# A change to a kernel

A Trainium2 kernel in raw Bass. Each change is traced through the code before it is run; then its result is given, and at the end why.

## The inputs

From the reference program:

~~~python
kernel_name = 'mk_xattn_ffn_d2_seqx_r2_c4c0eb'
~~~

The reference program's inputs, by name, type and shape:

~~~text
x: float32 [8, 512, 512]
ctx_768: float32 [8, 77, 384]
mask_1x1xSxS2_bk0: bool [1, 1, 512, 77]
mask_BxS2_bf1: bool [8, 77]
L0_xattn_ln_gamma: float32 [512]
L0_xattn_ln_beta: float32 [512]
L0_xattn_Wq: float32 [512, 1024]
L0_xattn_Wkv: float32 [384, 2048]
L0_xattn_Wo: float32 [1024, 512]
L0_xattn_bo: float32 [512]
L0_ffn_fast_b: float32 [16, 16]
L0_ffn_w_fc: float32 [2048, 512]
L0_ffn_w_proj: float32 [512, 2048]
L0_ffn_u: float32 [2048, 16]
L0_ffn_v: float32 [16, 512]
L0_ffn_gate: float32 []
L1_xattn_Wq: float32 [512, 512]
L1_xattn_Wk: float32 [384, 512]
L1_xattn_Wv: float32 [384, 512]
L1_xattn_Wo: float32 [512, 512]
L1_ffn_w1: float32 [2048, 512]
L1_ffn_conv_w: float32 [2048, 1, 3]
L1_ffn_conv_b: float32 [2048]
L1_ffn_w2: float32 [512, 2048]
~~~

## The kernel

This version passes the check below. Parts that the changes do not touch are left out, as marked.

~~~python
from contextlib import ExitStack
import concourse.bass as bass
from concourse import mybir
ALU = mybir.AluOpType
ACT = mybir.ActivationFunctionType
AX_X = mybir.AxisListType.X
F32 = mybir.dt.float32
F16 = mybir.dt.float16
BF16 = mybir.dt.bfloat16
U8 = mybir.dt.uint8
RMAX = bass.bass_isa.ReduceOp.max
RADD = bass.bass_isa.ReduceOp.add
P = 128
NSEQ, SEQ, DM = 8, 512, 512
NT = SEQ // P
KC = DM // P
NKEY, DCTX = 77, 384
CC = DCTX // P
NH = 16
HID = 2048
# ... lines 21 to 23 left out
TINY = 1e-30
MASKED = -1e30
ROUND = 12582912.0
# ... lines 27 to 29 left out
START = 1
ENGINES = ("sync", "gpsimd", "scalar", "vector", "tensor")
class Plan:
    def __init__(self, counter, name, lead, body, last, after=None):
# ... lines 34 to 37 left out
        self.base = after.total if after else {g: 0 for g in groups}
# ... lines 39 to 43 left out
    def before(self, part, b, product):
        names = [n for n, _ in self.lists[part]]
        at = names.index(product)
# ... lines 47 to 59 left out
class Space:
    def __init__(self, tensor, nbytes):
        self.tensor, self.nbytes, self.at = tensor, nbytes, 0
    def cut(self, shape, dtype, parts=P):
        n = 1
        for s in shape:
            n *= s
        width = 4 if dtype == F32 else (1 if dtype == U8 else 2)
        size = (n * width + 31) // 32 * 32
        v = self.tensor[0:parts, self.at // 2:(self.at + (n * width + 1) // 2 * 2) // 2]
        self.at += size
        assert self.at <= self.nbytes, (self.at, self.nbytes)
        if dtype != F16:
            v = v.bitcast(dtype)
        names = [chr(ord("a") + i) for i in range(len(shape))]
        if len(shape) > 1:
            v = v.rearrange(f"p ({' '.join(names)}) -> p {' '.join(names)}", **dict(zip(names[1:], shape[1:])))
        return v
def program(nc, d, out):
    ctx = ExitStack()
    with ctx:
        def sem(name):
            return ctx.enter_context(nc.semaphore(name))
        counters = []
        def counter(name):
            counters.append(sem(name))
            return counters[-1]
        W_BYTES, WORK_BYTES, TAIL0 = 57344, 95744, 3712
        x_sb = ctx.enter_context(nc.sbuf_tensor("x_sb", [P, NSEQ * NT, DM], F32))
        w_mem = ctx.enter_context(nc.sbuf_tensor("w_mem", [P, W_BYTES // 2], F16))
        work_mem = ctx.enter_context(nc.sbuf_tensor("work_mem", [P, WORK_BYTES // 2], F16))
        ctxT = ctx.enter_context(nc.sbuf_tensor("ctxT", [P, 2, CC, NSEQ * NKEY], F16))
        id16 = ctx.enter_context(nc.sbuf_tensor("id16", [P, P], F16))
        id32 = ctx.enter_context(nc.sbuf_tensor("id32", [P, P], F32))
# ... lines 94 to 96 left out
        consts = ctx.enter_context(nc.sbuf_tensor("consts", [P, 96], F32))
        cwb = ctx.enter_context(nc.sbuf_tensor("cwb", [P, 4 * MH], F32))
        psum = ctx.enter_context(nc.psum_tensor("psum", [P, 8, 512], F32))
        id_zero, id_done = sem("id_zero"), sem("id_done")
        amax_ctx = consts[:, 0:1]
        parts = {e: [] for e in ENGINES}
        def work():
            return Space(work_mem, WORK_BYTES)
        def weights():
            return Space(w_mem, W_BYTES)
        def bank16(i, n=1):
# ... lines 108 to 123 stand in the diff
                pool.memset(zero4[:], 0.0)
                pool.memset(epsilon[:], EPS)
                for m in (id16, id32):
                    pool.memset(m[:], 0.0).then_inc(id_zero, 1)
                pool.wait_ge(id_zero, 2)
# ... lines 129 to 197 stand in the diff
            def scalar(act):
                act.wait_ge(recs, 1)
                for i, (raw, w, _, _) in enumerate(mats):
                    act.activation(flat(w[:, 0]), flat(raw), ACT.Copy, scale=rec[:, i:i + 1]).then_inc(hi, 1)
            def vector(dve):
                steps = [0]
                def step(ins):
# ... lines 205 to 240 stand in the diff
                step(dve.tensor_tensor(sc_out, sc_out, top[:, i_o:i_o + 1], ALU.mult))
                dve.wait_ge(recs, 1)
                step(dve.tensor_scalar(qbias, qbias, rec[:, 0:1], None, ALU.mult))
                for i, (raw, w, _, _) in enumerate(mats):
                    dve.wait_ge(hi, i + 1)
# ... lines 246 to 252 stand in the diff
            with eng.Fori(0, NSEQ - 1) as b:
                body("body", b)
            body("last", NSEQ - 1)
# ... lines 256 to 260 left out
        norm_sems = [counter(f"norm_{n}") for n in ("stats", "meanvar", "rstd_step", "rstd", "xn")]
        norm_counts = {"sequences": 0, "steps": 0, "rstds": 0, "offsets": 0}
        class Norm:
            def __init__(self, space, double, tiles=NT, on_act=False):
# ... lines 265 to 282 left out
                self.stats_done, self.mv_done, self.rstd_steps, self.rstd_done, self.xn_done = norm_sems
            def statistics(self, dve, b):
                c = b + self.seqs
                for t in range(NT):
                    dve.bn_stats(self.stats[:, t, :], x_sb[:, b * NT + t, :]).then_inc(self.stats_done, 1)
                dve.wait_ge(self.stats_done, START + c * NT + NT)
                dve.memset(self.holder, 0.0)
                for t in range(NT):
                    dve.bn_aggr(self.mv[:, t, :], self.stats[:, t, :]).then_inc(self.mv_done, 1)
            def rstds(self, pool, b):
                c, n = b + self.seqs, 0
                rstds = self.rstds0 + b * self.per_rstds
                def step(ins):
                    nonlocal n
                    n += 1
                    ins.then_inc(self.rstd_steps, 1)
                    pool.wait_ge(self.rstd_steps, START + self.steps0 + b * self.per_steps + n)
                pool.wait_ge(self.mv_done, START + c * NT + NT)
                var = self.mv[:, :, 1]
                step(pool.tensor_tensor(self.t1, var, epsilon[:], ALU.add))
                if not self.double:
                    pool.tensor_tensor(self.rstd, self.t1, neghalf[:], ALU.pow).then_inc(self.rstd_done, 1)
                    if self.on_act:
                        self.offsets(pool, b)
                    return
                step(pool.tensor_tensor(self.t2, self.t1, neghalf[:], ALU.pow))
                step(pool.tensor_tensor(self.t1, self.t2, self.t2, ALU.mult))
                step(pool.tensor_tensor(self.t1, self.t1, var, ALU.mult))
                step(pool.tensor_tensor(self.t1, self.t1, epsilon[:], ALU.add))
                pool.tensor_tensor(self.t1, self.t1, neghalf[:], ALU.pow).then_inc(self.rstd_done, 1)
                pool.wait_ge(self.rstd_done, START + rstds + 1)
                pool.tensor_tensor(self.rstd, self.t1, self.t2, ALU.mult).then_inc(self.rstd_done, 1)
                if self.on_act:
                    self.offsets(pool, b)
# ... lines 317 to 323 left out
            def normalise(self, eng, b, t):
                if self.on_act:
                    eng.wait_ge(offset_steps, 2 * (b + self.seqs0) + 2)
                    eng.activation(self.xn[:, t % self.tiles, :], x_sb[:, b * NT + t, :], ACT.Identity,
                                   bias=self.offset[:, t:t + 1], scale=self.rstd[:, t:t + 1]).then_inc(self.xn_done, 1)
                    return
                self.wait_rstd(eng, b)
                eng.tensor_scalar(self.xn[:, t % self.tiles, :], x_sb[:, b * NT + t, :], self.mv[:, t, 0:1],
                                  self.rstd[:, t:t + 1], ALU.subtract, ALU.mult).then_inc(self.xn_done, 1)
# ... lines 333 to 337 left out
        offset_steps = sem("norm_offsets")
# ... lines 339 to 341 left out
        att_sems = {n: sem(f"att_{n}") for n in ATT}
# ... lines 343 to 347 left out
        def attention(L, D, w, mask):
            INNER = NH * D
            OC = INNER // P
            HPG = P // D
            GPB = 4 // HPG
            NU = 2 * NT
            OW = D if L == 0 else D + 1
            CPU = OC // 2
            s = work()
# ... lines 357 to 362 stand in the diff
            eT = s.cut([2, 2, 8, P], F16)
            mx, rinv, esum = (s.cut([2, 8], F32) for _ in range(3))
            o = s.cut([2, 4, P], F32)
            oT = s.cut([2, 2, OC, P], F16)
# ... lines 367 to 373 stand in the diff
            NK, NV = OC // 4, INNER // 512
            if L == 0:
                before_t = {0: ["wo"], 1: ["x2"], 2: ["wo"], 3: ["q1"], 4: ["wo"], 5: ["q3"], 6: ["wo"], 7: ["q6"]}
                after_t = {0: ["o", "x0"], 1: ["o", "x3"], 2: ["o"], 3: ["o", "q2"], 4: ["o"], 5: ["o", "q4"],
                           6: ["o", "q5"], 7: ["o", "q7"]}
                after_pv = {0: ["x1"], 1: ["q0"], 2: ["v0"], 4: ["k0"], 6: ["k1"], 7: ["v1"]}
            else:
                before_t = {0: ["wo"], 1: ["x2"], 2: ["wo"], 3: ["q0"], 4: ["wo"], 5: ["q1"], 6: ["wo"], 7: ["q3"]}
# ... lines 382 to 388 stand in the diff
                    if 0 <= at - back < NSEQ * NU:
                        made.append((kind, (at - back) // NU, (at - back) % NU))
                def fillers(names):
# ... lines 392 to 423 left out
            def tensor(pe):
# ... lines 425 to 465 left out
                def scores(b, u):
                    g0 = U0 + b * NU + u
# ... lines 468 to 480 left out
                def turn_e(b, u):
                    g0 = U0 + b * NU + u
# ... lines 483 to 488 left out
                def values(b, u):
                    g0 = U0 + b * NU + u
# ... lines 491 to 493 left out
                    pe.wait_ge(t_free, g0 + 1)
# ... lines 495 to 516 left out
                            n += 1
                    last.then_inc(f_full, 1)
                for it in turns:
# ... lines 520 to 525 stand in the diff
                                turn_e(b, i)
                            elif kind == "PV":
# ... lines 528 to 540 left out
            def scalar(act):
                def item_hi(p):
                    kind, b, i = p
                    act.wait_ge(f_full, item[p] + 1)
                    got = psum[:, bank(p), :]
# ... lines 546 to 560 left out
                    else:
                        t, j0 = (i // 2, 4 * (i % 2)) if L == 0 else (i, 0)
                        last = act.activation(oT[:, t % 2, 0, j0:j0 + 4, :], got.rearrange("p (j n) -> p j n", j=4),
                                              ACT.Copy)
                    last.then_inc(f_hi, 1)
                    if kind == "x" and i < NT - 2:
# ... lines 567 to 572 stand in the diff
                    g0 = U0 + b * NU + u
# ... lines 574 to 587 stand in the diff
                                for q_ in made:
                                    if q_[0] == "S":
                                        exponentials(q_[1], q_[2])
                        if n == 7 and it + 2 < NSEQ:
# ... lines 592 to 601 stand in the diff
                    m = mask[:, u // 2, :] if L == 0 else mask[:, b, :]
                    dve.wait_ge(s_full, g0 + 1)
                    dve.tensor_tensor(e[:, i].rearrange("p (a h) k -> p a h k", a=2),
                                      psum[:, 0:2, 0:4 * NKEY].rearrange("p a (h k) -> p a h k", h=4),
                                      m.unsqueeze(1).unsqueeze(1).to_broadcast([P, 2, 4, NKEY]),
                                      ALU.add).then_inc(s_free, 1)
                    dve.wait_ge(s_free, g0 + 1)
                    dve.tensor_reduce(mx[:, i], e[:, i], AX_X, ALU.max).then_inc(smax, 1)
                def sum_of_e(b, u):
                    g0 = U0 + b * NU + u
                    dve.wait_ge(sexp, g0 + 1)
                    dve.tensor_reduce(esum[:, g0 % 2], e[:, g0 % 2], AX_X, ALU.add).then_inc(summed, 1)
                    dve.wait_ge(summed, g0 + 1)
                    dve.reciprocal(rinv[:, g0 % 2], esum[:, g0 % 2]).then_inc(rec, 1)
                def turned_lo(b, u):
                    g0 = U0 + b * NU + u
                    dve.wait_ge(t_hi, g0 + 1)
                    dve.tensor_tensor(eT[0:NKEY, g0 % 2, 1].rearrange("p h n -> p (h n)"),
                                      psum[0:NKEY, 2:4, :].rearrange("p a n -> p (a n)"),
                                      eT[0:NKEY, g0 % 2, 0].rearrange("p h n -> p (h n)"),
                                      ALU.subtract).then_inc(t_free, 1)
                def divide(b, u):
                    g0 = U0 + b * NU + u
                    ov = psum[:, 4, 0:8 * OW].rearrange("p (a h x) -> p a h x", a=2, x=OW)
                    rv = rinv[:, g0 % 2].rearrange("p (a h) -> p a h", a=2)
                    dve.wait_ge(pv_full, g0 + 1)
                    if L == 1:
                        dve.reciprocal(rv, ov[:, :, :, D]).then_inc(rec, 1)
                    dve.wait_ge(rec, g0 + 1)
# ... lines 631 to 636 left out
                def item_lo(p):
                    kind, b, i = p
                    dve.wait_ge(f_hi, split[p] + 1)
                    got = psum[:, bank(p), :]
# ... lines 641 to 644 left out
                        last = dve.scalar_tensor_tensor(out=q[:, b % 2, 1, i, :], in0=got, scalar=w["qbias"][:, i:i + 1],
                                                        in1=q[:, b % 2, 0, i, :], op0=ALU.add, op1=ALU.subtract)
# ... lines 647 to 662 left out
                def add_to_x(p, b, t):
                    dve.wait_ge(f_full, item[p] + 1)
                    if L == 0:
                        dve.wait_ge(bo_added, BO0 + b * NT + t + 1)
                    xt = x_sb[:, b * NT + t, :]
# ... lines 668 to 676 stand in the diff
                            if p[0] == "S":
                                less_maximum(p[1], p[2])
# ... lines 679 to 683 left out
                                divide(p[1], p[2])
                            elif p[0] == "wo":
# ... lines 686 to 699 stand in the diff
                        pool.wait_ge(smax, g0 + 1)
                        pool.tensor_tensor(e[:, g0 % 2], e[:, g0 % 2],
                                           mx[:, g0 % 2].unsqueeze(2).to_broadcast([P, 8, NKEY]),
                                           ALU.subtract).then_inc(less, 1)
                        if L == 0 and n < NT:
                            xt = x_sb[:, it * NT + n, :]
# ... lines 706 to 714 stand in the diff
        tail = work()
        tail.at = WORK_BYTES - TAIL0
# ... lines 717 to 742 stand in the diff
            projT = sp_w.cut([MH, DM], F16)
            u_st = sp_w.cut([HID], BF16)
            v_rep = sp_w.cut([2, KC, P], F16)
            out_scale = sp_w.cut([DM], F32)
# ... lines 747 to 762 left out
            sums, scale, rscale = (small.cut([MH + KC], F32) for _ in range(3))
# ... lines 764 to 767 left out
            pj_scaled, pj_rounded = sem("prep_ffn0_proj_scaled"), sem("prep_ffn0_proj_rounded")
            u_fb_read, u_read, u_ready = (sem(f"prep_ffn0_{n}") for n in ("u_fb_read", "u_read", "u_ready"))
# ... lines 770 to 782 left out
            def sync(sp):
                for dst, src in ((uT[0:RANK], d["uT"]), (fb[0:RANK], d["fb"]),
                                 (vT, d["vT"].rearrange("(k p) n -> p k n", p=P)),
                                 (gate, d["gate"].to_broadcast([P, 1])), (sel, d["sel"])):
                    sp.dma_start(dst, src).then_inc(got, 16)
                sp.dma_start(raw_pj, d["w_proj"].rearrange("(m p) n -> p m n", p=P)).then_inc(got_pj, 16)
            def scalar(act):
# ... lines 790 to 802 left out
                for m in range(KC):
                    act.activation(raw_pj[:, m, :], raw_pj[:, m, :], ACT.Identity, bias=roundc,
                                   scale=rscale[:, MH + m:MH + m + 1]).then_inc(pj_rounded, 1)
# ... lines 806 to 859 left out
            def vector(dve):
                n = [0]
                def step(ins):
                    n[0] += 1
                    ins.then_inc(steps, 1)
                    dve.wait_ge(steps, n[0])
                step(dve.memset(roundc, ROUND))
                dve.wait_ge(got, 16 * 5)
                step(dve.tensor_reduce(rav, vT.rearrange("p k r -> p (k r)"), AX_X, ALU.max,
                                       apply_absolute_value=True))
                dve.tensor_copy(fb_rep[0:RANK], fb[0:RANK].unsqueeze(1).to_broadcast([RANK, 8, RANK])).then_inc(v_top, 1)
                dve.wait_ge(got_fc, 16)
                dve.tensor_reduce(sums[:, ACT_SUMS:MH], raw_fc[:, ACT_SUMS:MH, :], AX_X, ALU.add,
                                  apply_absolute_value=True)
# ... lines 874 to 1060 left out
                        dve.tensor_tensor(tmp[:, t, :], psum[:, 6 + t % 2, :], w["out_scale"], ALU.mult)\
# ... lines 1062 to 1086 left out
            def sync(sp):
                sp.dma_start(m8, d["mask1"].to_broadcast([P, NSEQ * NKEY])).then_inc(mask_in, 16)
            def vector(dve):
                dve.wait_ge(mask_in, 16)
                flat = mask.rearrange("p b k -> p (b k)")
                dve.tensor_copy(flat, m8).then_inc(steps, 1)
                dve.wait_ge(steps, 1)
                dve.tensor_scalar(flat, flat, 1.0, -MASKED, ALU.subtract, ALU.mult).then_inc(steps, 1)
                dve.wait_ge(steps, 2)
# ... lines 1096 to 1126 left out
            def sync(sp):
                for i in (6, 7):
                    sp.dma_start(place(i), source(i)).then_inc(got, 16)
# ... lines 1130 to 1151 left out
                def step(ins):
                    n[0] += 1
                    ins.then_inc(steps, 1)
                    dve.wait_ge(steps, n[0])
# ... lines 1156 to 1180 left out
        def ffn1(w):
# ... lines 1182 to 1192 left out
            YC, LB, FB = 6, 2, 4
# ... lines 1194 to 1234 left out
                def step(ins):
                    n[0] += 1
                    ins.then_inc(scales, 1)
                    dve.wait_ge(scales, START + seq * 3 + n[0])
# ... lines 1239 to 1383 left out
                    def step(ins):
                        n[0] += 1
                        ins.then_inc(hscale, 1)
                        dve.wait_ge(hscale, START + (b - 1) * 4 + n[0])
# ... lines 1388 to 1483 left out
            def gpsimd(pool):
                def lo(seq, t):
# ... lines 1486 to 1517 left out
            def sync(sp):
                for b in range(NSEQ):
                    sp.wait_ge(out_free, START + (b + 1) * NT)
                    sp.dma_start(out[b].rearrange("(t p) n -> p t n", p=P),
                                 x_sb[:, b * NT:(b + 1) * NT, :]).then_inc(stored, 16)
                sp.wait_ge(stored, 16 * NSEQ)
            for en, f in zip(ENGINES, (sync, gpsimd, scalar, vector, tensor)):
                parts[en].append(f)
        stored = sem("stored")
        meets = [0]
        met = sem("met")
        def meet():
            meets[0] += 1
            n = len(ENGINES) * meets[0]
            for e in ENGINES:
                def one(eng, n=n):
                    eng.drain().then_inc(met, 1)
# ... lines 1535 to 1546 stand in the diff
        meet()
# ... lines 1548 to 1554 stand in the diff
        beside_att1 = len(parts["sync"])
        attention(1, 32, w2, mask1)
# ... lines 1557 to 1564 left out
        def _(sp):
# ... lines 1566 to 1568 left out
        def _(pool):
# ... lines 1570 to 1572 left out
        def _(act):
# ... lines 1574 to 1576 left out
        def _(dve):
# ... lines 1578 to 1580 left out
        def _(pe):
# ... lines 1582 to 1615 left out
~~~

## The check

Each version is built for the chip and then run in the instruction-level simulator with its race detector on. The run must end, and the outputs must be finite and agree with the reference within bounds. A version can fail by a data race, a semaphore race, a deadlock, NaN or inf, wrong values, a read of memory that it has not written, or a refusal by the build. The simulator fills memory that was never written with NaN and refuses most reads of bytes that still belong to an earlier tile. The race detector takes semaphore waits and drains, with what follows from them, as order. Queue order serves between TensorE's matmuls and transposes, except in the row-tile case below; on another engine it does not order a compute instruction's write after an earlier compute instruction's read, whatever the distance. It also counts as data races, when nothing orders them, two engines on one PSUM bank and 32-partition quadrant, reads included; two matmuls from different row tiles of one tiling mode into one bank and quadrant; and two Pool instructions in which different Q7 cores both read or both write the same 16 partitions, the cores being counted from each operand's start partition. A wait on an engine's compute instruction covers its earlier compute instructions. Most reads of SBUF or PSUM bytes last written under another tensor's name are refused, padding included.

## Change 1, to the kernel above

~~~diff
--- before.py
+++ after.py
@@ -108,16 +108,17 @@
             return psum[:, i:i + n, :].rearrange("p b n -> p (b n)").bitcast(F16)\
                 .rearrange("p (j n) -> p j n", n=P)
         x_first, x_in = sem("x_first"), sem("x_in")
-        def load_x():
-            def sync(sp):
-                for b in range(NSEQ):
-                    sp.dma_start(x_sb[:, b * NT:(b + 1) * NT, :],
-                                 d["x"][b].rearrange("(t p) n -> p t n", p=P)).then_inc(x_in if b else x_first, 16)
-            parts["sync"].append(sync)
+        x_second, mask_in, mask_steps = sem("x_second"), sem("mask_in"), sem("mask_steps")
+        cleared0, scales_done = sem("att0_cleared"), sem("att0_score_scales")
+        att0_q1, att0_kbd, att0_v = [0], [None], [None]
+        def load_x(sp, b, done):
+            sp.dma_start(x_sb[:, b * NT:(b + 1) * NT, :],
+                         d["x"][b].rearrange("(t p) n -> p t n", p=P)).then_inc(done, 16)
+        def start_counters(sp, norms):
+            for c in counters:
+                if (c in norm_sems) == norms:
+                    sp.sem_inc(c, START)
         def phase_start():
-            def sync(sp):
-                for c in counters:
-                    sp.sem_inc(c, START)
             def gpsimd(pool):
                 pool.memset(ones[:], 1.0)
                 pool.memset(neghalf[:], -0.5)
@@ -129,69 +130,247 @@
                 for m in (id16, id32):
                     pool.affine_select(out=m[:], in_=m[:], compare_op=ALU.not_equal, fill=1.0, base=0,
                                        pattern=[[-1, P]], channel_multiplier=1).then_inc(id_done, 1)
-            parts["sync"].append(sync)
             parts["gpsimd"].append(gpsimd)
         ahead = {}
         FFN0_END, FFN0_WEIGHTS_END = WORK_BYTES - 4 * KC * DM, 2 * (2 * KC * HID + HID + 2 * KC * P + 2 * DM)
-        def prepare_attention(L, D, first):
+        def prepare_att0():
+            L, D = 0, 64
+            INNER = NH * D
+            OC = INNER // P
+            sp_w = weights()
+            wq = sp_w.cut([2, KC, INNER], F16)
+            wkv = sp_w.cut([2, CC, 2 * INNER], F16)
+            wo = sp_w.cut([2, OC, DM], F16)
+            xr = Space(x_sb[:].rearrange("p t n -> p (t n)").bitcast(F16), NSEQ * NT * DM * 4)
+            xr.at = 2 * NT * DM * 4
+            raw_c = xr.cut([CC, NSEQ * NKEY], F32)
+            gam, bet, gs, rowmax = (xr.cut([KC], F32) for _ in range(4))
+            am, top = xr.cut([8], F32), xr.cut([8], F32)
+            xr.at = 3 * NT * DM * 4
+            raw_k, raw_v = xr.cut([CC, INNER], F32), xr.cut([CC, INNER], F32)
+            xr.at = 6 * NT * DM * 4
+            raw_q = xr.cut([KC, INNER], F32)
+            sp_o = work()
+            sp_o.at = att0_q1[0]
+            raw_o = sp_o.cut([OC, DM], F32)
+            rec, tops_k = consts[:, 8:13], consts[:, 13:18]
+            qbias = consts[:, 23:31]
+            sc_exp, sc_out = consts[:, 31:32], consts[:, 32:33]
+            got_q, got_c, got_k, got_v, got_o, tops, all_tops, recs, hi, lo, o_steps, o_lo, bias_mm, steps = (
+                sem(f"prep_att0_{n}") for n in (
+                    "wq_loaded", "ctx_loaded", "wk_loaded", "wv_loaded", "wo_loaded", "maxima", "all_maxima",
+                    "reciprocals", "hi", "lo", "wo_hi", "wo_lo", "bias_mm", "steps"))
+            LO_Q, LO_C, LO_K, LO_V = KC, KC + 1, KC + 2, KC + 3
+            HI_O = KC + 4
+            wk = wkv[:, :, :, 0:INNER]
+            wv = wkv[:, :, :, INNER:2 * INNER]
+            n_steps = [0]
+            def sync(sp):
+                start_counters(sp, True)
+                sp.dma_start(raw_q, d["L0_wq"].rearrange("(k p) n -> p k n", p=P)).then_inc(got_q, 16)
+                sp.dma_start(gam, d["gamma"]).then_inc(got_q, 16)
+                sp.dma_start(bet, d["beta"]).then_inc(got_q, 16)
+                load_x(sp, 0, x_first)
+                sp.dma_start(raw_c, d["ctxT"].rearrange("(k p) n -> p k n", p=P)).then_inc(got_c, 16)
+                for raw, got, c in ((raw_k, got_k, 0), (raw_v, got_v, INNER)):
+                    sp.dma_start(raw, d["L0_wkv"][:, c:c + INNER].rearrange("(k p) n -> p k n", p=P)).then_inc(got, 16)
+                sp.dma_start(m8, d["mask0"].rearrange("(t p) k -> p t k", p=P)).then_inc(mask_in, 16)
+                load_x(sp, 1, x_second)
+                sp.dma_start(raw_o, d["L0_wo"].rearrange("(k p) n -> p k n", p=P)).then_inc(got_o, 16)
+                sp.dma_start(bo_b, d["bo"].rearrange("(a n) -> a n", a=1).to_broadcast([P, DM])).then_inc(bo_in, 16)
+            def load_rest(sp):
+                sp.wait_ge(bias_mm, 1)
+                sp.wait_ge(lo, LO_V)
+                for b in (6, 7, 3, 4, 5):
+                    load_x(sp, b, x_in)
+                sp.wait_ge(recs, 4)
+                sp.wait_ge(steps, done_steps[0])
+                load_x(sp, 2, x_in)
+            def tensor(pe):
+                pe.wait_ge(got_q, 48)
+                for j in range(INNER // P):
+                    for k in range(KC):
+                        last = pe.matmul(psum[:, 0, j:j + 1], raw_q[:, k, j * P:(j + 1) * P], bet[:, k:k + 1],
+                                         start=(k == 0), stop=(k == KC - 1))
+                last.then_inc(bias_mm, 1)
+            def clear(pool):
+                for i in range(2):
+                    pool.memset(att0_kbd[0][:, i].rearrange("p a j h k -> p (a j h k)"), 0.0).then_inc(cleared0, 1)
+                    pool.memset(att0_v[0][:, i].rearrange("p a h x -> p (a h x)"), 0.0).then_inc(cleared0, 1)
+            def all_maxima(pool, i, a, n):
+                pool.wait_ge(tops, i)
+                pool.partition_all_reduce(top[:, a:a + n], am[:, a:a + n], P, RMAX).then_inc(all_tops, 1)
+            def lo_of_wo(pool):
+                pool.wait_ge(hi, HI_O)
+                pool.tensor_tensor(wo[:, 1], raw_o, wo[:, 0], ALU.subtract).then_inc(o_lo, 1)
+            def step(dve, ins):
+                n_steps[0] += 1
+                ins.then_inc(steps, 1)
+                dve.wait_ge(steps, n_steps[0])
+            def maxima_of_q(dve):
+                dve.wait_ge(got_q, 48)
+                step(dve, dve.tensor_reduce(rowmax, raw_q, AX_X, ALU.max, apply_absolute_value=True))
+                dve.tensor_reduce(am[:, 1:2], rowmax, AX_X, ALU.max)
+                dve.tensor_reduce(am[:, 2:3], bet, AX_X, ALU.max, apply_absolute_value=True)
+                step(dve, dve.tensor_tensor(rowmax, rowmax, gam, ALU.mult))
+                dve.tensor_reduce(am[:, 0:1], rowmax, AX_X, ALU.max, apply_absolute_value=True).then_inc(tops, 1)
+            def reciprocal_of_q(dve):
+                dve.wait_ge(all_tops, 1)
+                step(dve, dve.scalar_tensor_tensor(out=top[:, 1:2], in0=top[:, 1:2], scalar=0.5, in1=top[:, 2:3],
+                                                   op0=ALU.mult, op1=ALU.mult))
+                step(dve, dve.tensor_tensor(top[:, 0:1], top[:, 0:1], top[:, 1:2], ALU.max))
+                step(dve, dve.tensor_scalar(tops_k[:, 0:1], top[:, 0:1], TINY, None, ALU.max))
+                step(dve, dve.reciprocal(rec[:, 0:1], tops_k[:, 0:1]))
+                dve.tensor_scalar(gs, gam, rec[:, 0:1], None, ALU.mult).then_inc(recs, 1)
+                dve.wait_ge(bias_mm, 1)
+                step(dve, dve.tensor_scalar(qbias, psum[:, 0, 0:INNER // P], rec[:, 0:1], None, ALU.mult))
+            def hi_of_q(act):
+                act.wait_ge(recs, 1)
+                for k in range(KC):
+                    act.activation(wq[:, 0, k, :], raw_q[:, k, :], ACT.Copy, scale=gs[:, k:k + 1]).then_inc(hi, 1)
+            def lo_of_q(dve):
+                dve.wait_ge(recs, 1)
+                for k in range(KC):
+                    dve.wait_ge(hi, k + 1)
+                    dve.scalar_tensor_tensor(out=wq[:, 1, k, :], in0=raw_q[:, k, :], scalar=gs[:, k:k + 1],
+                                             in1=wq[:, 0, k, :], op0=ALU.mult, op1=ALU.subtract).then_inc(lo, 1)
+            def maximum_of(dve, raw, got, i):
+                dve.wait_ge(got, 16)
+                return dve.tensor_reduce(am[:, i:i + 1], raw.rearrange("p c n -> p (c n)"), AX_X, ALU.max,
+                                         apply_absolute_value=True)
+            def reciprocals(dve, i, a, n):
+                dve.wait_ge(all_tops, i)
+                step(dve, dve.tensor_scalar(tops_k[:, a - 2:a - 2 + n], top[:, a:a + n], TINY, None, ALU.max))
+                dve.reciprocal(rec[:, a - 2:a - 2 + n], tops_k[:, a - 2:a - 2 + n]).then_inc(recs, 1)
+            def hi_of(act, raw, w, i, r):
+                act.wait_ge(recs, r)
+                act.activation(w[:, 0], raw, ACT.Copy, scale=rec[:, i - 2:i - 1]).then_inc(hi, 1)
+            def lo_of(dve, raw, w, i, r, n):
+                dve.wait_ge(recs, r)
+                dve.wait_ge(hi, n)
+                dve.scalar_tensor_tensor(out=w[:, 1], in0=raw, scalar=rec[:, i - 2:i - 1], in1=w[:, 0],
+                                         op0=ALU.mult, op1=ALU.subtract).then_inc(lo, 1)
+            def scaled_wo(act):
+                act.wait_ge(recs, 4)
+                act.activation(wo[:, 0], raw_o, ACT.Copy, scale=rec[:, 4:5]).then_inc(o_steps, 1)
+                act.wait_ge(o_steps, 1)
+                act.activation(raw_o, raw_o, ACT.Copy, scale=rec[:, 4:5]).then_inc(hi, 1)
+            def score_scales(dve):
+                dve.wait_ge(recs, 2)
+                dve.tensor_copy(amax_ctx, tops_k[:, 1:2])
+                step(dve, dve.tensor_tensor(sc_exp, tops_k[:, 2:3], tops_k[:, 1:2], ALU.mult))
+                dve.scalar_tensor_tensor(out=sc_exp, in0=tops_k[:, 0:1], scalar=float(D) ** -0.5, in1=sc_exp,
+                                         op0=ALU.mult, op1=ALU.mult).then_inc(scales_done, 1)
+            def out_scale(dve):
+                step(dve, dve.tensor_tensor(sc_out, tops_k[:, 3:4], tops_k[:, 1:2], ALU.mult))
+                step(dve, dve.tensor_tensor(sc_out, sc_out, tops_k[:, 4:5], ALU.mult))
+                done_steps[0] = n_steps[0]
+                rows_of_mask(dve, sc_out)
+            def vector_after(p, dve):
+                if p == ("x", 0, NT - 1):
+                    maximum_of(dve, raw_c, got_c, 3)
+                elif p == ("q", 0, 0):
+                    maximum_of(dve, raw_k, got_k, 4).then_inc(tops, 1)
+                elif p == ("q", 0, 1):
+                    maximum_of(dve, raw_v, got_v, 5).then_inc(tops, 1)
+                elif p == ("q", 0, 2):
+                    reciprocals(dve, 2, 3, 2)
+                    score_scales(dve)
+                elif p == ("q", 0, 3):
+                    lo_of(dve, raw_c, ctxT[:], 3, 2, LO_C)
+                elif p == ("q", 0, 4):
+                    lo_of(dve, raw_k, wk, 4, 2, LO_K)
+                elif p == ("q", 0, 5):
+                    reciprocals(dve, 3, 5, 1)
+                elif p == ("q", 0, 6):
+                    lo_of(dve, raw_v, wv, 5, 3, LO_V)
+                elif p == ("q", 0, 7):
+                    mask_rows(dve)
+                elif p == ("k", 0, 1):
+                    maximum_of(dve, raw_o, got_o, 6).then_inc(tops, 1)
+                elif p == ("v", 0, 0):
+                    reciprocals(dve, 4, 6, 1)
+                elif p == ("v", 0, 1):
+                    out_scale(dve)
+            def scalar_after(p, act):
+                if p == ("q", 0, 2):
+                    hi_of(act, raw_c, ctxT[:], 3, 2)
+                elif p == ("q", 0, 3):
+                    hi_of(act, raw_k, wk, 4, 2)
+                elif p == ("q", 0, 5):
+                    hi_of(act, raw_v, wv, 5, 3)
+                elif p == ("v", 0, 1):
+                    scaled_wo(act)
+            def tensor_before(p, pe):
+                if p == ("q", 0, 0):
+                    pe.wait_ge(lo, LO_Q)
+                elif p == ("k", 0, 0):
+                    pe.wait_ge(lo, LO_K)
+                elif p == ("v", 0, 0):
+                    pe.wait_ge(lo, LO_V)
+                elif p == ("wo", 0, 0):
+                    pe.wait_ge(o_lo, 1)
+            def scalar_before(p, act):
+                if p == ("q", 0, 0):
+                    act.wait_ge(steps, qbias_step[0])
+                elif p in (("k", 0, 0), ("v", 0, 0)):
+                    act.wait_ge(cleared0, 4)
+                elif p == ("q", 1, 0):
+                    act.wait_ge(o_lo, 1)
+            def vector_start(dve, statistics):
+                maxima_of_q(dve)
+                statistics()
+                reciprocal_of_q(dve)
+                qbias_step[0] = n_steps[0]
+                lo_of_q(dve)
+            def gpsimd_start(pool, rstds):
+                clear(pool)
+                all_maxima(pool, 1, 0, 3)
+                rstds(0)
+                all_maxima(pool, 2, 3, 2)
+                all_maxima(pool, 3, 5, 1)
+                rstds(1)
+                all_maxima(pool, 4, 6, 1)
+                lo_of_wo(pool)
+            done_steps, qbias_step = [29], [11]
+            parts["sync"].append(sync)
+            parts["tensor"].append(tensor)
+            return dict(wq=wq, wkv=wkv, wo=wo, qbias=qbias, sc_exp=sc_exp, sc_out=sc_out, vector_after=vector_after,
+                        scalar_after=scalar_after, tensor_before=tensor_before, scalar_before=scalar_before,
+                        vector_start=vector_start, gpsimd_start=gpsimd_start, hi_of_q=hi_of_q, load_rest=load_rest)
+        def prepare_attention(L, D):
             INNER = NH * D
             OC = INNER // P
             sp_w, sp_r = weights(), work()
             wq = sp_w.cut([2, KC, INNER], F16)
             wkv = sp_w.cut([2, CC, 2 * INNER], F16)
             wo = sp_w.cut([2, OC, DM], F16)
-            if first:
-                raw_q = sp_r.cut([KC, INNER], F32)
-                raw_kv = sp_r.cut([CC, 2 * INNER], F32)
-            else:
-                pre, pre_w = work(), weights()
-                pre.at, pre_w.at = FFN0_END, FFN0_WEIGHTS_END
-                raw_q = pre.cut([KC, INNER], F32)
-                raw_kv = pre_w.cut([CC, 2 * INNER], F32)
+            pre, pre_w = work(), weights()
+            pre.at, pre_w.at = FFN0_END, FFN0_WEIGHTS_END
+            raw_q = pre.cut([KC, INNER], F32)
+            raw_kv = pre_w.cut([CC, 2 * INNER], F32)
             raw_o = sp_r.cut([OC, DM], F32)
-            raw_c = sp_r.cut([CC, NSEQ * NKEY], F32) if first else None
-            gam, bet = sp_r.cut([KC], F32), sp_r.cut([KC], F32)
-            base = 8 if first else 40
+            base = 40
             am, top, rec = (consts[:, base + 5 * i:base + 5 * i + 5] for i in range(3))
             qbias = consts[:, base + 15:base + 23]
             sc_exp, sc_out = consts[:, base + 23:base + 24], consts[:, base + 24:base + 25]
             name = f"prep_att{L}"
-            got_q, got_kv, got_c, got_o, scaled, tops, all_tops, recs, hi, bias_mm, consts_done = (
+            got_q, got_kv, got_o, tops, all_tops, recs, hi, consts_done = (
                 sem(f"{name}_{n}") for n in
-                ("wq_loaded", "wkv_loaded", "ctx_loaded", "wo_loaded", "gamma", "maxima", "all_maxima", "reciprocals",
-                 "hi", "bias_mm", "consts"))
-            mats = [(raw_q, wq, got_q, 48 if first else 16), (raw_kv, wkv, got_kv, 16 if first else 32)] + \
-                ([(raw_c, ctxT[:], got_c, 16)] if first else []) + [(raw_o, wo, got_o, 16)]
+                ("wq_loaded", "wkv_loaded", "wo_loaded", "maxima", "all_maxima", "reciprocals", "hi", "consts"))
+            mats = [(raw_q, wq, got_q, 16), (raw_kv, wkv, got_kv, 32), (raw_o, wo, got_o, 16)]
             n = len(mats)
             i_o = n - 1
             def flat(ap):
                 return ap.rearrange("p a b -> p (a b)")
             def load_qkv(sp):
                 sp.dma_start(raw_q, d[f"L{L}_wq"].rearrange("(k p) n -> p k n", p=P)).then_inc(got_q, 16)
-                if first:
-                    sp.dma_start(gam, d["gamma"]).then_inc(got_q, 16)
-                    sp.dma_start(bet, d["beta"]).then_inc(got_q, 16)
-                    sp.dma_start(raw_kv, d["L0_wkv"].rearrange("(k p) n -> p k n", p=P)).then_inc(got_kv, 16)
-                else:
-                    for i, m in enumerate(("L1_wk", "L1_wv")):
-                        sp.dma_start(raw_kv[:, :, i * INNER:(i + 1) * INNER],
-                                     d[m].rearrange("(k p) n -> p k n", p=P)).then_inc(got_kv, 16)
+                for i, m in enumerate(("L1_wk", "L1_wv")):
+                    sp.dma_start(raw_kv[:, :, i * INNER:(i + 1) * INNER],
+                                 d[m].rearrange("(k p) n -> p k n", p=P)).then_inc(got_kv, 16)
             def sync(sp):
-                if first:
-                    load_qkv(sp)
-                    sp.dma_start(raw_c, d["ctxT"].rearrange("(k p) n -> p k n", p=P)).then_inc(got_c, 16)
-                    sp.dma_start(bo_b, d["bo"].rearrange("(a n) -> a n", a=1)
-                                 .to_broadcast([P, DM])).then_inc(bo_in, 16)
                 sp.dma_start(raw_o, d[f"L{L}_wo"].rearrange("(k p) n -> p k n", p=P)).then_inc(got_o, 16)
             ahead[f"att{L}"] = load_qkv
-            def tensor(pe):
-                if first:
-                    pe.wait_ge(got_q, 48)
-                    for j in range(INNER // P):
-                        for k in range(KC):
-                            last = pe.matmul(psum[:, 0, j:j + 1], raw_q[:, k, j * P:(j + 1) * P], bet[:, k:k + 1],
-                                             start=(k == 0), stop=(k == KC - 1))
-                    last.then_inc(bias_mm, 1)
             def gpsimd(pool):
                 pool.wait_ge(tops, 1)
                 pool.partition_all_reduce(top[:, 0:n], am[:, 0:n], P, RMAX).then_inc(all_tops, 1)
@@ -205,36 +384,15 @@
                     steps[0] += 1
                     ins.then_inc(consts_done, 1)
                     dve.wait_ge(consts_done, steps[0])
-                if first:
-                    for i in (1, 2):
-                        dve.wait_ge(mats[i][2], mats[i][3])
-                        dve.tensor_reduce(am[:, i:i + 1], flat(mats[i][0]), AX_X, ALU.max, apply_absolute_value=True)
-                    dve.wait_ge(got_q, 48)
-                    dve.wait_ge(bias_mm, 1)
-                    step(dve.tensor_copy(qbias, psum[:, 0, 0:INNER // P]))
-                    for k in range(KC):
-                        dve.tensor_scalar(raw_q[:, k, :], raw_q[:, k, :], gam[:, k:k + 1], None,
-                                          ALU.mult).then_inc(scaled, 1)
-                    dve.wait_ge(scaled, KC)
-                    step(dve.tensor_reduce(am[:, 4:5], qbias, AX_X, ALU.max, apply_absolute_value=True))
-                else:
-                    step(dve.memset(qbias, 0.0))
+                step(dve.memset(qbias, 0.0))
                 for i, (raw, w, got, loads) in enumerate(mats):
-                    if first and i in (1, 2):
-                        continue
                     dve.wait_ge(got, loads)
                     ins = dve.tensor_reduce(am[:, i:i + 1], flat(raw), AX_X, ALU.max, apply_absolute_value=True)
                 step(ins)
-                if first:
-                    ins = dve.tensor_tensor(am[:, 0:1], am[:, 0:1], am[:, 4:5], ALU.max)
-                else:
-                    ins = dve.tensor_copy(am[:, 4:5], am[:, 0:1])
-                ins.then_inc(tops, 1)
+                dve.tensor_copy(am[:, 4:5], am[:, 0:1]).then_inc(tops, 1)
                 dve.wait_ge(all_tops, 1)
                 step(dve.tensor_scalar(top[:, 0:n], top[:, 0:n], TINY, None, ALU.max))
                 dve.reciprocal(rec[:, 0:n], top[:, 0:n]).then_inc(recs, 1)
-                if first:
-                    step(dve.tensor_copy(amax_ctx, top[:, 2:3]))
                 step(dve.tensor_tensor(sc_out, top[:, 1:2], amax_ctx, ALU.mult))
                 step(dve.scalar_tensor_tensor(out=sc_exp, in0=top[:, 0:1], scalar=float(D) ** -0.5, in1=sc_out,
                                               op0=ALU.mult, op1=ALU.mult))
@@ -246,7 +404,7 @@
                     ins = dve.scalar_tensor_tensor(out=flat(w[:, 1]), in0=flat(raw), scalar=rec[:, i:i + 1],
                                                    in1=flat(w[:, 0]), op0=ALU.mult, op1=ALU.subtract)
                 step(ins)
-            for e, f in zip(ENGINES, (sync, gpsimd, scalar, vector, tensor)):
+            for e, f in zip(ENGINES[0:4], (sync, gpsimd, scalar, vector)):
                 parts[e].append(f)
             return dict(wq=wq, wkv=wkv, wo=wo, qbias=qbias, sc_exp=sc_exp, sc_out=sc_out)
         def each_sequence(eng, body):
@@ -357,6 +515,7 @@
             norm = Norm(s, double=(L == 0), tiles=2, on_act=True)
             kbd = s.cut([2, 2, OC, HPG, NKEY], F16)
             v = s.cut([2, 2, NH, OW], F16)
+            att0_q1[0] = s.at + 2 * 2 * OC * SEQ
             q = s.cut([2, 2, OC, SEQ], F16)
             xT = s.cut([2, KC, SEQ], F16)
             e = s.cut([2, 8, NKEY], F32)
@@ -367,7 +526,10 @@
             assert s.at <= (WORK_BYTES - TAIL0 if L == 0 else ATT1_END), s.at
             (s_full, s_free, smax, less, sexp, summed, t_full, t_hi, t_free, pv_full, rec, pv_free, f_full, f_hi, f_free,
              bo_added) = (att_sems[n] for n in ATT)
-            cleared = sem(f"att{L}_cleared")
+            cleared = sem(f"att{L}_cleared") if L else None
+            if L == 0:
+                att0_kbd[0], att0_v[0] = kbd, v
+                w = prepare_att0()
             wq, wkv, wo = w["wq"], w["wkv"], w["wo"]
             first3 = ((0, 0), (0, 1), (1, 0))
             U0, BO0 = att_done["units"], att_done["bo"]
@@ -382,7 +544,11 @@
                 after_t = {0: ["o", "x0"], 2: ["o"], 4: ["o"], 5: ["q2"], 6: ["o"]}
                 after_pv = {0: ["x1"], 1: ["x3"], 2: ["v0"], 3: ["k0"]}
             STATS = 3 if L == 0 else 5
+            LEAD_ITEMS = [["x0", "x1", "x2", "x3"], ["q0", "q1"], ["q2", "q3"], ["q4", "q5"], ["q6", "q7"], ["k0", "k1"],
+                          ["v0"], ["v1"]]
             def products(it, n):
+                if L == 0 and it == -1:
+                    return [(name[0], 0, int(name[1])) for name in LEAD_ITEMS[n]]
                 at = it * NU + n
                 made = []
                 def unit(kind, back):
@@ -520,6 +686,8 @@
                     for n in range(NU):
                         for p in products(it, n):
                             kind, b, i = p
+                            if L == 0:
+                                w["tensor_before"](p, pe)
                             if kind == "S":
                                 scores(b, i)
                             elif kind == "T":
@@ -567,6 +735,8 @@
                         norm.normalise(act, b, i + 2)
                 def exponentials(b, u):
                     g0 = U0 + b * NU + u
+                    if L == 0 and g0 == 0:
+                        act.wait_ge(scales_done, 1)
                     act.wait_ge(less, g0 + 1)
                     act.activation(e[:, g0 % 2], e[:, g0 % 2], ACT.Exp, scale=w["sc_exp"]).then_inc(sexp, 1)
                 def turned_hi(b, u):
@@ -574,14 +744,20 @@
                     act.wait_ge(t_full, g0 + 1)
                     act.activation(eT[0:NKEY, g0 % 2, 0].rearrange("p h n -> p (h n)"),
                                    psum[0:NKEY, 2:4, :].rearrange("p a n -> p (a n)"), ACT.Copy).then_inc(t_hi, 1)
+                if L == 0:
+                    w["hi_of_q"](act)
                 norm.normalise(act, 0, 0)
                 norm.normalise(act, 0, 1)
                 for it in turns:
                     for n in range(NU):
                         made = products(it, n)
                         for p in made:
+                            if L == 0:
+                                w["scalar_before"](p, act)
                             if p in split:
                                 item_hi(p)
+                            if L == 0:
+                                w["scalar_after"](p, act)
                             if p[0] == "T":
                                 turned_hi(p[1], p[2])
                             if p[0] == "T" or (p[0] == "S" and p[1:] == (0, 0)):
@@ -592,10 +768,11 @@
                             norm.normalise(act, it + 2, 0)
                             norm.normalise(act, it + 2, 1)
             def vector(dve):
-                dve.memset(kbd.rearrange("p i a j h k -> p (i a j h k)"), 0.0)
-                for i in range(2):
-                    dve.memset(v[:, i, 0].rearrange("p h x -> p (h x)"), 1.0)
-                    dve.memset(v[:, i, 1].rearrange("p h x -> p (h x)"), 0.0).then_inc(cleared, 1)
+                if L:
+                    dve.memset(kbd.rearrange("p i a j h k -> p (i a j h k)"), 0.0)
+                    for i in range(2):
+                        dve.memset(v[:, i, 0].rearrange("p h x -> p (h x)"), 1.0)
+                        dve.memset(v[:, i, 1].rearrange("p h x -> p (h x)"), 0.0).then_inc(cleared, 1)
                 def less_maximum(b, u):
                     g0 = U0 + b * NU + u
                     i = g0 % 2
@@ -668,9 +845,13 @@
                     dve.scalar_tensor_tensor(out=xt, in0=psum[:, bank(p), :],
                                              scalar=out_rows[:, t:t + 1] if L == 0 else w["sc_out"], in1=xt,
                                              op0=ALU.mult, op1=ALU.add).then_inc(f_free, 1)
+                def statistics():
+                    dve.wait_ge(x_first, 16)
+                    norm.statistics(dve, 0)
                 if L == 0:
-                    dve.wait_ge(x_first, 16)
-                norm.statistics(dve, 0)
+                    w["vector_start"](dve, statistics)
+                else:
+                    norm.statistics(dve, 0)
                 for it in turns:
                     for n in range(NU):
                         for p in products(it, n):
@@ -686,14 +867,22 @@
                                 add_to_x(p, p[1], p[2])
                             else:
                                 item_lo(p)
+                            if L == 0:
+                                w["vector_after"](p, dve)
                         if n == STATS and it + 2 < NSEQ:
                             if L == 0 and it == -1:
-                                dve.wait_ge(x_in, 16 * (NSEQ - 1))
+                                dve.wait_ge(x_second, 16)
+                            elif L == 0 and it == 0:
+                                dve.wait_ge(x_in, 16 * (NSEQ - 2))
                             norm.wait_tiles(dve, it + 1)
                             norm.statistics(dve, it + 2)
             def gpsimd(pool):
-                norm.rstds(pool, 0)
-                norm.rstds(pool, 1)
+                if L == 0:
+                    w["gpsimd_start"](pool, lambda b: norm.rstds(pool, b))
+                    pool.wait_ge(bo_in, 16)
+                else:
+                    norm.rstds(pool, 0)
+                    norm.rstds(pool, 1)
                 for it in range(NSEQ):
                     for n in range(NU):
                         g0 = U0 + it * NU + n
@@ -706,9 +895,11 @@
                             pool.tensor_tensor(xt, xt, bo_b, ALU.add).then_inc(bo_added, 1)
                         if n == STATS and it + 2 < NSEQ:
                             norm.rstds(pool, it + 2)
-            def nothing(sp):
-                pass
-            for en, f in zip(ENGINES, (nothing, gpsimd, scalar, vector, tensor)):
+            def sync(sp):
+                if L == 0:
+                    start_counters(sp, False)
+                    w["load_rest"](sp)
+            for en, f in zip(ENGINES, (sync, gpsimd, scalar, vector, tensor)):
                 parts[en].append(f)
         bo_in = sem("bo_in")
         ATT1_END = WORK_BYTES - 3 * KC * HID - 2 * NSEQ * 4 * NKEY
@@ -717,26 +908,20 @@
         m8, mask0 = tail.cut([NT, NKEY], U8), tail.cut([NT, NKEY], F32)
         out_rows, rany = tail.cut([NT], F32), tail.cut([NT], F32)
         bo_b = tail.cut([DM], F32)
-        def prepare_mask(sc_out):
-            mask_in, steps = sem("mask_in"), sem("mask_steps")
-            def sync(sp):
-                sp.dma_start(m8, d["mask0"].rearrange("(t p) k -> p t k", p=P)).then_inc(mask_in, 16)
-            def vector(dve):
-                n = [0]
-                def step(ins):
-                    n[0] += 1
-                    ins.then_inc(steps, 1)
-                    dve.wait_ge(steps, n[0])
-                dve.wait_ge(mask_in, 16)
-                dve.wait_ge(bo_in, 16)
-                step(dve.tensor_copy(mask0, m8))
-                step(dve.tensor_reduce(out_rows, mask0, AX_X, ALU.max))
-                step(dve.reciprocal(rany, out_rows))
-                step(dve.tensor_tensor(out_rows, out_rows, rany, ALU.mult))
-                step(dve.tensor_scalar(out_rows, out_rows, 1.0, sc_out, ALU.subtract, ALU.add))
-                step(dve.tensor_scalar(mask0, mask0, 1.0, -MASKED, ALU.subtract, ALU.mult))
-            parts["sync"].append(sync)
-            parts["vector"].append(vector)
+        mask_count = [0]
+        def mask_step(dve, ins):
+            mask_count[0] += 1
+            ins.then_inc(mask_steps, 1)
+            dve.wait_ge(mask_steps, mask_count[0])
+        def mask_rows(dve):
+            dve.wait_ge(mask_in, 16)
+            mask_step(dve, dve.tensor_copy(mask0, m8))
+            dve.tensor_reduce(out_rows, mask0, AX_X, ALU.max)
+            mask_step(dve, dve.tensor_scalar(mask0, mask0, 1.0, -MASKED, ALU.subtract, ALU.mult))
+        def rows_of_mask(dve, sc_out):
+            mask_step(dve, dve.reciprocal(rany, out_rows))
+            mask_step(dve, dve.tensor_tensor(out_rows, out_rows, rany, ALU.mult))
+            mask_step(dve, dve.tensor_scalar(out_rows, out_rows, 1.0, sc_out, ALU.subtract, ALU.add))
         def prepare_ffn0():
             sp_w, sp_r = weights(), work()
             fcT = sp_w.cut([KC, HID], F16)
@@ -1535,12 +1720,8 @@
                     eng.wait_ge(met, n)
                 parts[e].append(one)
         phase_start()
-        w0 = prepare_attention(0, 64, True)
-        prepare_mask(w0["sc_out"])
-        load_x()
-        meet()
+        attention(0, 64, None, mask0)
         beside_att0 = len(parts["sync"])
-        attention(0, 64, w0, mask0)
         meet()
         w1 = prepare_ffn0()
         parts["sync"].insert(beside_att0, ahead["ffn0"])
@@ -1548,7 +1729,7 @@
         beside_ffn0 = len(parts["sync"])
         ffn0(w1)
         meet()
-        w2 = prepare_attention(1, 32, False)
+        w2 = prepare_attention(1, 32)
         parts["sync"].insert(beside_ffn0, ahead["att1"])
         mask1 = prepare_mask1()
         meet()
~~~

### Trace

1. Hunks in order.
- Semaphores: `load_x` becomes per sequence; `x_second`, `mask_in`, `mask_steps`, `cleared0` and `scales_done` appear; `start_counters` is split by `norms`.
- `prepare_att0`: raw matrices sit in `x_sb` (sequences 2 to 7), `raw_o` in `q[:, 1]` of `work_mem`, plus consts 8 to 32 and PSUM bank 0 for the bias.
- `prepare_attention` keeps only layer 1.
- `attention`: lead products spelled out as `LEAD_ITEMS`; hooks before each product on PE and ACT and after each on ACT and DVE; clears for L=0 go to Pool; `sync` carries the rest of the loads.
- The mask becomes `mask_rows` and `rows_of_mask`, on `mask0`, `out_rows`, `rany`.
- Program: the meet between preparation and attention 0 is gone.

2. Space in `x_sb`. One sequence is 4·512·4 = 8192 bytes. `raw_c` at 16384 takes 3·616·4 = 7392; four [4] F32 cuts take 32 each and two [8] cuts 32 each, giving 7584 ≤ 8192, inside sequence 2. `raw_k` and `raw_v` take 12288 each from 24576, ending at 49152: sequences 3, 4, 5. `raw_q` takes 16384 from 49152: sequences 6 and 7. Sequences 0 and 1 stay clear. `raw_o` is 8·512·4 = 16384 bytes and `q[:, 1]` is 2·8·512·2 = 16384, an exact fit.

3. Is `x_sb` overwritten too soon? `load_rest` waits `bias_mm` 1 and `lo` LO_V = 7. The four q lows, then c, k and v make 7, each behind its `hi`, so sequences 3 to 7 are free. The bias matmuls that read `raw_q` are covered by `bias_mm`. Sequence 2, with `am`, `top` and `gs`, waits `recs` 4 and `steps`. That order protects the bytes.

4. Norm counters start from `start_counters(sp, True)`, issued before the loads. DVE passes `dve.wait_ge(got_q, 48)` before its first statistics, and those DMAs are issued after the increments. Pool reaches `rstds(0)` after `all_maxima(pool, 1, 0, 3)` waits `tops` 1, which follows the same loads. Ordered.

5. `maxima_of_q`, instruction by instruction on DVE.
- D1: `step(dve, dve.tensor_reduce(rowmax, raw_q, ...))` writes `rowmax`; `steps` reaches 1 and is waited on.
- D2: `dve.tensor_reduce(am[:, 1:2], rowmax, AX_X, ALU.max)` reads `rowmax`, with no increment and no wait.
- D3: the reduce of `bet` into `am[:, 2:3]`, no wait.
- D4: `step(dve, dve.tensor_tensor(rowmax, rowmax, gam, ALU.mult))` writes `rowmax`; its wait for `steps` 2 stands behind D4.
Does anything order D2's read before D4's write? The last wait before D4 is for D1. Queue order on VectorE does not serve for a write after an earlier read under the stated check, whatever the distance. The wait on D4 covers D2 only for what follows D4. D2 and D4 touch the same 16 bytes on 128 partitions, so this pair is an unordered read and write. The Trainium skill's VectorE page likewise says the pipeline DRAIN is a start-to-start gap, not a visibility fence.

6. Could the `rowmax` overlap be harmless because another engine's semaphore intervenes? Nothing between D2 and D4 waits on any semaphore. In contrast `scaled_wo` puts `act.wait_ge(o_steps, 1)` between reading `raw_o` and rewriting it in place, which closes the identical hazard there. The suspicion in step 5 stands.

7. `mask_rows`: the copy into `mask0` is waited on; then `dve.tensor_reduce(out_rows, mask0, AX_X, ALU.max)` reads `mask0` with no wait, and the `tensor_scalar` rewrites `mask0` in place. The removed code had `step(...)` around that reduce, plus three more steps before the rewrite. A second unordered pair of the same kind.

8. Step counts. Before and inside `reciprocal_of_q`: 2 from the maxima, 4 from the reciprocal chain, 1 for `qbias`, so 7. Later: `reciprocals` at q2 gives 8, `score_scales` 9, q5 10, v0 11, `out_scale` 12 and 13. The initial lists are `done_steps, qbias_step = [29], [11]`, overwritten with 13 and 7 only when the vector part is traced. The printed functions stand in the order sp, pool, act, dve, pe. If they are traced once in that order, ACT waits for `steps` 11 before q item 0 while DVE stops at 7 until `item_lo` of q0 gets its `f_hi`; SP would then also wait for an unreachable 29. That would be a hang. Lines 1557 to 1564 and 1582 to 1615 are left out, so a prior pass that fills the lists cannot be excluded.

9. Remaining places. `raw_o` versus q of sequence 1: ACT holds q item (1, 0) with `act.wait_ge(o_lo, 1)`, and Pool's `o_lo` follows the `hi` from the in-place scaling. `tensor_before` holds wo on `o_lo` 1. `cleared0` reaches 4 from two memsets for each of two slots, matching `act.wait_ge(cleared0, 4)`. The ones column is not needed for L=0, since OW = D. `sc_exp` is read by ACT after `scales_done`. Pool operands are all in SBUF. `bo_b` is read after Pool's `bo_in` wait.

10. Weighing. The `rowmax` pair is met among the first VectorE instructions, before any product item, on every schedule and without any left-out line. The `mask0` pair repeats it later. The possible hang from 11 and 29 would only come at q item 0, later in time, and depends on the tracing order. The forecast is a data race on `rowmax`, with the hang as the main alternative.

Verdict before the run: it fails with a data race (chance of passing: 5 in 100).

### Result

The version deadlocked.

~~~text
DeadlockException: Deadlock detected!
simulate(): machine quiescent with 52 timeline(s) still parked — deadlock:
  core 0 I-1011: parked on SemWait { wait: SyncWait { sync_type: semaphore, id: 147, ant_name: Some("prep_att0_steps"), wait_mode: sem_ge_imm, wait_value: Some(11), wait_reg: None }, receive_overhead_ns: 4 }
  core 0 I-116: parked on SemWait { wait: SyncWait { sync_type: semaphore, id: 143, ant_name: Some("prep_att0_lo"), wait_mode: sem_ge_imm, wait_value: Some(7), wait_reg: None }, receive_overhead_ns: 0 }
  core 0 I-218: parked on SemWait { wait: SyncWait { sync_type: semaphore, id: 139, ant_name: Some("prep_att0_maxima"), wait_mode: sem_ge_imm, wait_value: Some(2), wait_reg: None }, receive_overhead_ns: 35 }
[cut]
~~~

## Trying a fix

Step 8 found it: I-1011 is ACT waiting `prep_att0_steps` 11 while DVE stops at 7; `prep_att0_lo` 7 and `prep_att0_maxima` 2 starve behind it. The message is cut. Steps 5 and 7's pairs are stepped too, making the true counts 8 and 14.

~~~diff
--- before.py
+++ after.py
@@ -212,5 +212,5 @@
                 step(dve, dve.tensor_reduce(rowmax, raw_q, AX_X, ALU.max, apply_absolute_value=True))
                 dve.tensor_reduce(am[:, 1:2], rowmax, AX_X, ALU.max)
-                dve.tensor_reduce(am[:, 2:3], bet, AX_X, ALU.max, apply_absolute_value=True)
+                step(dve, dve.tensor_reduce(am[:, 2:3], bet, AX_X, ALU.max, apply_absolute_value=True))
                 step(dve, dve.tensor_tensor(rowmax, rowmax, gam, ALU.mult))
                 dve.tensor_reduce(am[:, 0:1], rowmax, AX_X, ALU.max, apply_absolute_value=True).then_inc(tops, 1)
@@ -333,5 +333,5 @@
                 all_maxima(pool, 4, 6, 1)
                 lo_of_wo(pool)
-            done_steps, qbias_step = [29], [11]
+            done_steps, qbias_step = [14], [8]
             parts["sync"].append(sync)
             parts["tensor"].append(tensor)
@@ -917,5 +917,5 @@
             dve.wait_ge(mask_in, 16)
             mask_step(dve, dve.tensor_copy(mask0, m8))
-            dve.tensor_reduce(out_rows, mask0, AX_X, ALU.max)
+            mask_step(dve, dve.tensor_reduce(out_rows, mask0, AX_X, ALU.max))
             mask_step(dve, dve.tensor_scalar(mask0, mask0, 1.0, -MASKED, ALU.subtract, ALU.mult))
         def rows_of_mask(dve, sc_out):
~~~

DVE now makes three steps in `maxima_of_q` and five in `reciprocal_of_q`, so ACT's wait for 8 falls on `qbias`; six later steps make SP's 14. The wait after the reduce of `bet` covers the earlier read of `rowmax`, and `mask0` is rewritten only after its reduce. No other printed wait counts `mask_steps`. A fault in left-out lines, hidden by the deadlock, remains the main risk. Chance of passing: 77 in 100.

The patched version passed the check.

The run confirms 8 and 14 as reachable targets, so the patch cures the hang; no chip run was made. It does not show that either added wait was needed. Of the two added waits, only the one after the reduce of `bet` moves these counts from 7 and 13; the one after the reduce of `mask0` counts `mask_steps`. `done_steps` and `qbias_step` still copy counts by hand; asserting them where DVE now reassigns them would expose a later mismatch.

## Why change 1 failed

The deciding rule comes from the code: a wait value read from a mutable Python cell is fixed when its line is traced, and a later write to the cell does not alter it. Before the change, `step` on DVE waited for a count it had just made itself, and the removed `meet()` held the other engines back. A chip would hang too: the Trainium skill's page on debugging hangs names unsatisfiable semaphore waits as a cause.

The trace in hindsight. Step 8 had the numbers and the tracing order, then let go because "a prior pass that fills the lists cannot be excluded". Printed code excludes it: `n_steps = [0]` is never reset, so a second pass would start at 13 and make its first DVE wait 14, out of reach in one run.

Step 3 closed sequence 2 on the `steps` wait without its number, an unreachable 29.

Steps 5 and 10 made the `rowmax` pair the forecast failure, with the hang only as the alternative. The deadlocked run went past that pair, since Pool already waits for `prep_att0_maxima` 2, and it names no race; it never reached step 7's `mask0` pair, and the patched version orders both. The VectorE warning cited in step 5 measures reads after writes, not a write after a read.

To carry over. When a change passes a semaphore target between engine parts through a mutable cell, check which part is traced first and compare the value it will read with the increments that do not themselves depend on that wait. Use counters that are never reset to test whether an earlier tracing pass is possible.
